# Two cross-attentions, mixture of experts, six windowed transformer layers

A Trainium2 kernel in raw Bass, and a series of changes to it. Each change is traced through the code, then its result is given.

The kernel keeps the activations of 16 batches in SBUF as `X` and `Y` and runs each attention as 64 units, four per batch. `Pipeline` gives PE, ACT, DVE and Pool a list of stages with a skew: in slot `c` a stage works on unit `c - skew`, in the listed order, with the steady part in a hardware loop, unrolled eight times in the attentions. PE writes matmul products and transposes into the eight banks of `bank`, ACT and DVE read them out, Pool computes norm factors, and SP issues loads, the copies of values between partitions, and the stores. Each stage increments a semaphore of its own, and consumers wait for a count built by `upto`, which adds `CREDIT` to the number of finished units or batches. Most work buffers have two slots chosen by unit or batch parity, and the waits on consumers' counts protect their reuse.

## The inputs

The reference program's inputs, by name, type and shape:

~~~text
x: float32 [16, 128, 128]
ctx_1024: float32 [16, 128, 128]
L0_xattn_w_q: float32 [128, 128]
L0_xattn_b_q: float32 [128]
L0_xattn_w_k: float32 [128, 128]
L0_xattn_b_k: float32 [128]
L0_xattn_w_v: float32 [128, 128]
L0_xattn_b_v: float32 [128]
L0_xattn_w_out: float32 [128, 128]
L0_xattn_b_out: float32 [128]
L0_ffn_router_w: float32 [16, 128]
L0_ffn_router_b: float32 [16]
L0_ffn_expert_w: float32 [16, 128, 128]
L1_xattn_gamma_x: float32 [128]
L1_xattn_beta_x: float32 [128]
L1_xattn_gamma_l: float32 [128]
L1_xattn_beta_l: float32 [128]
L1_xattn_Wq: float32 [128, 512]
L1_xattn_Wkv: float32 [128, 1024]
L1_xattn_Wo: float32 [512, 128]
L1_ffn_Wqkv: float32 [6, 128, 3072]
L1_ffn_q_scale: float32 [6, 64]
L1_ffn_k_scale: float32 [6, 64]
L1_ffn_Wo: float32 [6, 1024, 128]
L1_ffn_ln_g: float32 [6, 128]
L1_ffn_ln_b: float32 [6, 128]
L1_ffn_W1: float32 [6, 128, 682]
L1_ffn_b1: float32 [6, 682]
L1_ffn_W2: float32 [6, 341, 128]
L1_ffn_b2: float32 [6, 128]
~~~

## The kernel

This version passes the check below. Parts that the changes do not touch are left out, as marked.

~~~python
from contextlib import ExitStack
import concourse.bass as bass
from concourse import mybir
F32 = mybir.dt.float32
BF16 = mybir.dt.bfloat16
F32R = mybir.dt.float32r
ALU = mybir.AluOpType
ACT = mybir.ActivationFunctionType
AX = mybir.AxisListType
B, S, D = 16, 128, 128
HALF = D // 2
UNITS = 4 * B
UNROLL = 8
LN_EPS = 1e-5
CREDIT = 1
A_HEADS, A_DIM = 16, 8
EXPERTS, TOP_K, MOE_EPS = 16, 6, 1e-10
C_HEADS, C_DIM = 8, 64
C_INNER = C_HEADS * C_DIM
LAYERS, L_HEADS, L_DIM, WINDOW = 6, 16, 64, 32
L_INNER = L_HEADS * L_DIM
W_CHUNKS = 3 * L_INNER // 512
BAND = 2 * WINDOW
WINDOWS = S // WINDOW
PIECES = ((0, 1), (2, 3, 4), (5,))
FF = int(D * 4 * 2 / 3)
CHUNKS = [(c, min(128, FF - c)) for c in range(0, FF, 128)]
QK_SCALE = 8.0
MASKED = -1e30
K_IDENT, K_SHIFT, K_COS, K_SIN, K_COST, K_SINT, K_HEAD = 0, 128, 256, 384, 512, 640, 768
K_ALL = K_HEAD + A_HEADS
class Pipeline:
    def __init__(self, eng, stages, units, unroll, per_batch):
        self.eng, self.stages, self.units, self.unroll, self.per_batch = eng, stages, units, unroll, per_batch
        self.depth = max(skew for skew, _ in stages)
        assert self.depth <= unroll and units % unroll == 0 and unroll % per_batch == 0
    def slot(self, first_unit, first_batch, c):
        for skew, fn in self.stages:
            k = c - skew
            if isinstance(first_unit, int) and not 0 <= first_unit + k < self.units:
                continue
            fn(first_unit + k, first_batch + k // self.per_batch, k % self.unroll)
    def start(self, *slots):
        for c in slots:
            self.slot(0, 0, c)
    def steady(self):
        with self.eng.Fori(1, self.units // self.unroll) as i:
            for c in range(self.unroll):
                self.slot(i * self.unroll, i * (self.unroll // self.per_batch), c)
    def finish(self, *slots):
        for c in slots:
            self.slot(self.units, self.units // self.per_batch, c)
def drive(eng, stages, units, unroll, per_batch):
    pipe = Pipeline(eng, stages, units, unroll, per_batch)
    pipe.start(*range(unroll))
    pipe.steady()
    pipe.finish(*range(pipe.depth))
def build(nc, t, out):
    with ExitStack() as ctx:
        def sb(name, shape, dt=F32):
            return ctx.enter_context(nc.sbuf_tensor(name, shape, dt))
        def sem(name):
            return ctx.enter_context(nc.semaphore(name))
        def upto(before, n):
            return before + (max(n, 0) if isinstance(n, int) else n) + CREDIT
        bank = ctx.enter_context(nc.psum_tensor("bank", [128, 8, 512], F32))
        X = sb("X", [128, B, D])
        Y = sb("Y", [128, B, D])
        early = sb("early", [128, 2 * B * D])
        CTX = early[:, 0:B * D].rearrange("p (b n) -> p b n", n=D)
# ... lines 71 to 78 left out
        cbf = sb("cbf", [128, 384], BF16)
        ident_bf, mask_bf = cbf[:, 0:128], cbf[:, 128:384]
        minus_half = sb("minus_half", [128, 8])
        l_mask = sb("l_mask", [128, 2 * BAND], BF16)
        sm = sb("sm", [128, 2, 512])
        prob = sb("prob", [128, 2, 512])
# ... lines 85 to 106 left out
        xcT = sb("xcT", [128, 2, 2, 128])
        stash = sb("stash", [128, 2 * 2 * 4 * 2 * (L_DIM + 1)])
        a_km = stash[:, 0:1024].rearrange("p (k h n) -> p k h n", k=2, h=4)
        l_v2, l_v3 = (stash[:, 1040 * k:1040 * (k + 1)].rearrange("p (b u r n) -> p b u r n", b=2, u=4, r=2)
# ... lines 111 to 180 left out
        def stage_sems(prefix, names):
            made = {n: sem(prefix + n) for n in names.split()}
            stage_all.extend(made.values())
            return made
        core = "s_done peaked sub_done exp_done turned probT_done pv_done rsum_done o_done "
        a = stage_sems("a_", core + "stats ln_stat pool_ln ln_rstd n_done x_turned xT_done proj qk_done v_done "
                 "km_done o_turned oT_done out_done biased res_done")
# ... lines 188 to 197 left out
        block = ctx.enter_context(nc.Block())
        def apart(eng):
            eng.sem_inc(passed[eng.engine], 1)
        def one(t3, b):
            return t3[:, bass.ds(b, 1), :].rearrange("p a n -> p (a n)")
        @block.sync
        def _(sp):
# ... lines 205 to 225 left out
            for w in range(WINDOWS):
                first = max(w - 1, 0) * WINDOW
                rows = slice(w * WINDOW, (w + 1) * WINDOW)
                for p in range(2):
                    sp.dma_start(l_mask[rows, p * BAND:(p + 1) * BAND],
                                 t["const_bf"][rows, 128 + first:128 + first + BAND]).then_inc(ld_mask, 16)
            for k, n in enumerate(("gamma_x", "beta_x", "gamma_l", "beta_l")):
                sp.dma_start(c_g[:, k:k + 1], t["L1_xattn_" + n].rearrange("(p a) -> p a", a=1)).then_inc(ld_c, 16)
# ... lines 234 to 236 left out
            sp.wait_ge(c["n1_done"], upto(0, B))
            def layer(name, ly):
                x = t["L1_ffn_" + name]
                v = x[bass.ds(ly, 1)]
                return v.rearrange("a b c -> (a b) c") if len(x.shape) == 3 else v.rearrange("a b -> (a b)")
            def load_projections(ly):
                sp.dma_start(l_raw, layer("Wqkv", ly)).then_inc(ld_raw, 16)
            def load_output(ly):
                sp.dma_start(l_wo[:], layer("Wo", ly).rearrange("(c p) n -> p c n", p=128)).then_inc(ld_lw, 16)
            def load_feed_forward(ly):
                sp.dma_start(f_w1[:], layer("W1", ly)).then_inc(ld_fw, 16)
                full = FF // 128 * 128
                sp.dma_start(f_w2[:, 0:full // 128, :],
                             layer("W2", ly)[0:full].rearrange("(c p) n -> p c n", p=128)).then_inc(ld_fw, 16)
                sp.dma_start(f_w2[0:FF - full, full // 128, :], layer("W2", ly)[full:FF]).then_inc(ld_fw, 16)
                sp.dma_start(f_g[:, 0:1], layer("ln_g", ly).rearrange("(p a) -> p a", a=1)).then_inc(ld_fw, 16)
                sp.dma_start(f_g[:, 1:2], layer("ln_b", ly).rearrange("(p a) -> p a", a=1)).then_inc(ld_fw, 16)
                for s in range(2):
                    for k, (c0, n) in enumerate(CHUNKS):
                        sp.dma_start(f_b1[0:n, s, k:k + 1], layer("b1", ly)[s * FF + c0:s * FF + c0 + n]
                                     .rearrange("(p a) -> p a", a=1)).then_inc(ld_fw, 16)
                sp.dma_start(f_b2[:], layer("b2", ly).partition_broadcast(128)).then_inc(ld_fw, 16)
            def move_values(ub, b, k):
                sp.wait_ge(l["v_done"], upto(ub, 4 * b + 4))
                apart(sp)
                if not isinstance(b, int) or b >= 2:
                    sp.wait_ge(l["pv_done"], upto(ub, 4 * b - 4))
                    apart(sp)
                for dst, half, at in ((l_v2, 0, 32), (l_v2, 1, 32), (l_v3, 0, 64), (l_v3, 1, 0)):
                    sp.dma_start(dst[64 * half:64 * half + 64, k], l_v[at:at + 64, k, half]).then_inc(moved, 16)
            def serve_layer(ly, last):
                ub = ly * UNITS
                if not last:
                    sp.wait_ge(l["w_split"], upto(0, (ly + 1) * W_CHUNKS))
                    apart(sp)
                    load_projections(ly + 1)
                for b in range(2):
                    move_values(ub, b, b)
                with sp.Fori(1, B // 2) as i:
                    for k in range(2):
                        move_values(ub, 2 * i + k, k)
                if not last:
                    sp.wait_ge(l["out_done"], upto(0, (ly + 1) * B))
                    apart(sp)
                    load_output(ly + 1)
                    sp.wait_ge(f["y_done"], upto(0, (ly + 1) * 4))
                    apart(sp)
                    load_feed_forward(ly + 1)
            load_projections(0)
            load_output(0)
            load_feed_forward(0)
            with sp.Fori(0, LAYERS - 1) as ly:
                serve_layer(ly, False)
            serve_layer(LAYERS - 1, True)
            for g in range(4):
                sp.wait_ge(summed, g + 1)
                sp.dma_start(out[4 * g:4 * g + 4].rearrange("b s d -> s b d"), X[:, 4 * g:4 * g + 4]).then_inc(stored, 16)
            sp.wait_ge(stored, 64)
        FW_DMAS = 5 + 2 * len(CHUNKS) + 1
        @block.gpsimd
        def _(pool):
            pool.memset(minus_half[:], -0.5)
            pool.memset(a_v[:, :, :, A_DIM:], 1.0)
            pool.memset(c_v[:, :, :, :, C_DIM:], 1.0)
            pool.memset(l_v[:, :, :, :, :, L_DIM:], 1.0)
            pool.memset(m_p[:, :, EXPERTS:], -1.0)
            pool.memset(xsT[:, :, 0:1], 0.0).then_inc(preset, 1)
            pool.wait_ge(preset, 1)
            def rstd(dst, var, chain, n, done):
                apart(pool)
                pool.tensor_scalar(dst, var, LN_EPS, None, ALU.add).then_inc(chain, 1)
                pool.wait_ge(chain, upto(0, n + 1))
                pool.tensor_tensor(dst, dst, minus_half[:, 0:dst.shape[1]], ALU.pow).then_inc(done, 1)
            def a_rstd(u, b, j):
                if j % 4 == 0:
                    pool.wait_ge(a["ln_stat"], upto(0, b + 1))
                    rstd(ln_rs[:, 0:1], ln_mv[:, 0, 1:2], a["pool_ln"], b, a["ln_rstd"])
# ... lines 314 to 340 left out
            pool.wait_ge(ld_sc, 32)
            for k, at in enumerate((K_COS, K_SIN)):
                base = const[:, at:at + 2 * L_DIM]
                if k == 0:
                    v = l_sc[:]
                    ins = pool.tensor_tensor(
                        l_tab[:, :, 0].rearrange("p l q n -> p l (q n)"), v.rearrange("p l q n -> p l (q n)"),
                        base[:, None, :].broadcast_to([128, LAYERS, 2 * L_DIM]), ALU.mult)
                else:
                    for q in range(2):
                        ins = pool.tensor_tensor(
                            l_tab[:, :, 1, q].rearrange("p l (s n) -> p l s n", s=2),
                            l_sc[:, :, q].rearrange("p l (s n) -> p l s n", s=2)[:, :, ::-1, :],
                            base[:, q * L_DIM:(q + 1) * L_DIM].rearrange("p (s n) -> p s n", s=2)[:, None]
                            .broadcast_to([128, LAYERS, 2, L_DIM // 2]), ALU.mult)
            ins.then_inc(tables, 1)
            def c_rstd(u, b, j):
                if j % 4 == 0:
                    pool.wait_ge(c["ln_stat"], upto(0, b + 1))
                    rstd(ln_rs[:, 0:2], ln_mv[:, 0:2, 1], c["pool_ln"], b, c["ln_rstd"])
            def c_rstd2(u, b, j):
                if j % 4 == 0:
                    pool.wait_ge(c["ln_stat2"], upto(0, b + 1))
                    rstd(ln_rs[:, 2:3], ln_mv[:, 2, 1:2], c["pool_ln2"], b, c["ln_rstd2"])
            def y_rstd(u, b, j):
                if j % 4 == 3:
                    pool.wait_ge(c["y_stat"], upto(0, b + 1))
                    rstd(ln_rs[:, 3:4], ln_mv[:, 3, 1:2], c["y_pool"], b, c["y_rstd"])
# ... lines 369 to 399 left out
            def rest_of_layer(ly, att, nxt):
                att.steady()
                att.finish(0)
                feed_forward(ly)
                if nxt is not None:
                    nxt.start(*range(UNROLL))
# ... lines 406 to 414 left out
        def _(pe):
# ... lines 416 to 447 left out
            def a_scores(u, b, j):
                pe.wait_ge(a["km_done"], upto(0, u + 1))
                pe.wait_ge(a["qk_done"], upto(0, b + 1))
                pe.wait_ge(a["sub_done"], upto(0, u - 1))
                pe.matmul(bank[:, 3 + j % 2, :], a_q[:, j // 4], a_km[:, j % 2].rearrange("p h n -> p (h n)"),
                          start=True, stop=True).then_inc(a["s_done"], 1)
            def a_pv(u, b, j):
                pe.wait_ge(a["probT_done"], upto(0, u + 1))
                pe.wait_ge(a["v_done"], upto(0, b + 1))
                pe.wait_ge(a["o_done"], upto(0, u))
                for h in range(4):
                    w = A_DIM + 1
# ... lines 460 to 462 left out
            def a_turn_o(u, b, j):
                if j % 4 == 3:
                    pe.wait_ge(a["o_done"], upto(0, u + 1))
                    pe.wait_ge(a["res_done"], upto(0, b))
                    pe.transpose(bank[:, 7, 0:128], a_o[:, j // 4], ident).then_inc(a["o_turned"], 1)
            def a_output(u, b, j):
                if j % 4 == 3:
                    pe.wait_ge(a["oT_done"], upto(0, b + 1))
                    pe.matmul(bank[:, 7, 128:256], a_oT[:, j // 4], waT[:, 3], start=True, stop=True)\
                      .then_inc(a["out_done"], 1)
            drive(pe, [(2, a_turn_x), (6, lambda u, b, j: turn(a, 0, u, j)), (4, a_scores), (8, a_turn_o), (7, a_pv),
                       (8, a_output), (2, a_project)], UNITS, UNROLL, 4)
            def m_logits(g):
                pe.wait_ge(m["xT_done"], upto(0, g + 1))
                for b in range(4 * g, 4 * g + 4):
                    ins = pe.matmul(bank[:, 0, b * EXPERTS:(b + 1) * EXPERTS], m_xT[:, b], rwT[:], start=True,
                                    stop=True)
                ins.then_inc(m["logits"], 1)
# ... lines 481 to 490 left out
            def m_experts(u, b, j):
                pe.wait_ge(m["x_copied"], upto(0, b + 1))
                for q in range(4):
# ... lines 494 to 497 left out
                    ins = pe.matmul(bank[:, 4 * j + q, :], m_x[:, j],
                                    ew[:, 4 * q:4 * q + 4, :].rearrange("p e n -> p (e n)"), start=True, stop=True)
                    if q == 1:
                        ins.then_inc(m["low_done"], 1)
# ... lines 502 to 511 left out
            def c_values(u, b, j):
                tile = j % 4
                if tile < 2:
                    pe.wait_ge(c["kvT_done"], upto(0, b + 1))
                    pe.wait_ge(c["v_done"], upto(0, b * 2 + tile))
                    pe.matmul(bank[:, 1, :], c_kvT[:, j // 4, tile], c_wkv[:, C_INNER:], start=True, stop=True)\
                      .then_inc(c["v_proj"], 1)
            def c_project(u, b, j):
# ... lines 520 to 523 left out
                both = c_kvT[:, k].rearrange("p t n -> p (t n)")
                pe.matmul(bank[:, 0, 0:128], c_wq[:, w], c_kvT[:, k, 1], start=True, stop=True)
                pe.matmul(bank[:, 0, 128:384], c_wkv[:, w], both, start=True, stop=True)
                pe.matmul(bank[:, 0, 384:512], c_wks[:, w], c_kvT[:, k, 0], start=True, stop=True)\
                  .then_inc(c["qk_proj"], 1)
            def c_scores(u, b, j):
                pe.wait_ge(c["evac_done"], upto(0, u + 1))
                pe.wait_ge(c["rope_done"], upto(0, u + 1))
                pe.wait_ge(c["sub_done"], upto(0, u))
                for h in range(2):
                    r = slice(64 * h, 64 * h + 64)
                    ins = pe.matmul(bank[:, 3 + h, 0:256], c_q[r, j % 2], c_k[r, j % 2], start=True, stop=True)
                ins.then_inc(c["s_done"], 1)
            def c_pv(u, b, j):
                pe.wait_ge(c["probT_done"], upto(0, u + 1))
                pe.wait_ge(c["v_done"], upto(0, b * 2 + 2))
                pe.wait_ge(c["o_done"], upto(0, u))
                w = C_DIM + 1
                for h in range(2):
# ... lines 543 to 547 left out
            def c_turn_o(u, b, j):
                pe.wait_ge(c["o_done"], upto(0, u + 1))
                pe.wait_ge(c["oT_done"], upto(0, u))
                pe.wait_ge(c["res_done"], upto(0, b))
                pe.transpose(bank[:, 7, 0:128], o[:, j % 2, 0:128], ident).then_inc(c["o_turned"], 1)
# ... lines 553 to 562 left out
            def attention(ly):
# ... lines 564 to 572 left out
                    g = j % 4
                    high, low = (w[:].rearrange("p (t n) -> p t n", t=3) for w in (w_high, w_low))
                    passes = ((0, high), (0, low), (1, high))
                    pe.wait_ge(l["x_split"], upto(bb, b + 1))
                    pe.wait_ge(l["rot_done"], upto(ub, u))
                    for n, (part, w) in enumerate(passes):
                        ins = pe.matmul(bank[:, 0, :].rearrange("p (q n) -> p q n", q=2), xs_part[:, part, j // 4],
                                        w[:, 0:2, 256 * g:256 * g + 256], start=n == 0, stop=n == 2)
                    ins.then_inc(l["qk_proj"], 1)
                    pe.wait_ge(l["v_done"], upto(ub, u))
                    for n, (part, w) in enumerate(passes):
                        ins = pe.matmul(bank[:, 1, 0:256], xs_part[:, part, j // 4], w[:, 2, 256 * g:256 * g + 256],
                                        start=n == 0, stop=n == 2)
                    ins.then_inc(l["v_proj"], 1)
                def l_turn_qk(u, b, j):
                    pe.wait_ge(l["qk_done"], upto(ub, u + 1))
                    pe.wait_ge(l["qkT_done"], upto(ub, u))
                    for n in range(4):
                        ins = pe.transpose(bank[:, 2, n * 128:(n + 1) * 128],
                                           l_qk[:, j % 2, n * 128:(n + 1) * 128], ident)
                    ins.then_inc(l["qk_turned"], 1)
                def l_turn(u, b, j):
                    pe.wait_ge(l["exp_done"], upto(ub, u + 1))
                    pe.wait_ge(l["probT_done"], upto(ub, u))
                    pe.wait_ge(l["o_done"], upto(ub, u))
                    for r in range(2):
                        ins = pe.transpose(bank[:, 5, r * 128:(r + 1) * 128], prob[:, j % 2, r * 128:(r + 1) * 128],
                                           ident)
                    ins.then_inc(l["turned"], 1)
                def l_scores(u, b, j):
                    pe.wait_ge(l["qkT_done"], upto(ub, u + 1))
                    pe.wait_ge(l["sub_done"], upto(ub, u))
                    for r in range(2):
                        pe.matmul(bank[:, 3 + r, 0:2 * BAND], ident_bf, l_mask[:], start=True, stop=False,
                                  skip_group_check=True)
                    for p in range(2):
                        for w in range(WINDOWS):
                            keys = 256 + 128 * p + max(w - 1, 0) * WINDOW
                            queries = 128 * p + w * WINDOW
                            for r in range(2):
                                rows = slice(64 * r, 64 * r + 64)
                                ins = pe.matmul(bank[w * WINDOW:(w + 1) * WINDOW, 3 + r, BAND * p:BAND * (p + 1)],
                                                l_qkT[rows, j % 2, queries:queries + WINDOW],
                                                l_qkT[rows, j % 2, keys:keys + BAND],
                                                start=False, stop=True, skip_group_check=True)
                    ins.then_inc(l["s_done"], 1)
                def l_pv(u, b, j):
                    pe.wait_ge(l["probT_done"], upto(ub, u + 1))
                    pe.wait_ge(l["o_done"], upto(ub, u))
                    if j % 4 == 0:
                        pe.wait_ge(moved, (ly * B + b + 1) * 64)
                    apart(pe)
                    k, g = j // 4, j % 4
                    values = ((l_v[:, k, 0], l_v[:, k, 0], l_v2[:, k], l_v3[:, k]),
                              (l_v3[:, k], l_v3[:, k], l_v2[:, k], l_v[:, k, 1]))
                    for r in range(2):
                        for w in range(WINDOWS):
                            for p in range(2):
                                rows = slice(64 * p, 64 * p + 64)
                                at = 256 + (L_DIM + 1) * r
                                ins = pe.matmul(bank[w * WINDOW:(w + 1) * WINDOW, 6 - p, at:at + L_DIM + 1],
                                                probT[rows, j % 2, 128 * r + w * WINDOW:128 * r + (w + 1) * WINDOW],
                                                values[p][w][rows, g, r], start=True, stop=True,
                                                skip_group_check=True)
                    ins.then_inc(l["pv_done"], 1)
                def l_turn_o(u, b, j):
                    r = j % 4
                    pe.wait_ge(l["o_done"], upto(ub, u + 1))
                    pe.wait_ge(l["oT_done"], upto(ub, u))
                    pe.wait_ge(l["res_done"], upto(bb, b))
                    turned = b + (r + 6) // 4 + 1
                    if isinstance(turned, int):
                        turned = min(turned, B)
                    pe.wait_ge(l["xs_done"], upto(bb * 2, turned * 2))
                    for p in range(2):
                        ins = pe.transpose(bank[:, 7, p * 128:(p + 1) * 128], o[:, j % 2, p * 128:(p + 1) * 128],
                                           ident)
                    ins.then_inc(l["o_turned"], 1)
                def l_output(u, b, j):
                    if j % 4 == 3:
                        pe.wait_ge(l["oT_done"], upto(ub, u + 1))
                        turned = b + 3
                        if isinstance(turned, int):
                            turned = min(turned, B)
# ... lines 657 to 660 left out
                        ins.then_inc(l["out_done"], 1)
                return Pipeline(pe, [(6, l_turn), (1, l_project), (4, l_scores), (6, l_pv), (3, l_turn_qk),
                                     (7, l_turn_o), (7, l_output), (0, l_turn_x)], UNITS, UNROLL, 4)
            def feed_forward(ly, last):
                fb, ub = ly * 4, ly * UNITS
                def f_shift(g):
# ... lines 667 to 671 left out
                    else:
                        pe.wait_ge(f["n_done"], upto(0, fb + g))
                    pe.matmul(v[:, :, 0:HALF], ident, yg[:, :, 0:HALF], start=True, stop=True)
                    pe.matmul(v[:, :, HALF:], shift_t, yg[:, :, HALF:], start=True, stop=True).then_inc(f["xs"], 1)
                def f_turn(g):
                    pe.wait_ge(f["n_done"], upto(0, fb + g + 1))
# ... lines 678 to 683 left out
                def f_hidden(g, k):
# ... lines 685 to 688 left out
                    if i == 0:
                        pe.wait_ge(l["sub_done"], upto(ub, UNITS))
                    if i == 1:
                        pe.wait_ge(l["probT_done"], upto(ub, UNITS))
                        pe.wait_ge(l["o_done"], upto(ub, UNITS))
                    at = 3 + i % 2 * 2
                    pe.matmul(bank[0:n, at, :], f_w1[:, FF + c0:FF + c0 + n], f_nT[:, g % 2], start=True, stop=True)
                    pe.matmul(bank[0:n, at + 1, :], f_w1[:, c0:c0 + n], f_nT[:, g % 2], start=True, stop=True)\
                      .then_inc(f["hidden"], 1)
                def f_out(g):
# ... lines 699 to 708 left out
                    ins.then_inc(f["out_mm"], 1)
                return f_shift, f_turn, f_hidden, f_out
            def rest_of_layer(ly, att, nxt):
                shift, turn_n, hidden, output = feed_forward(ly, nxt is None)
# ... lines 713 to 771 left out
        def _(act):
            def exp(s, base, u, j, scale):
                act.wait_ge(s["sub_done"], upto(base, u + 1))
                act.wait_ge(s["turned"], upto(base, u - 1))
                act.activation(prob[:, j % 2, :], sm[:, j % 2, :], ACT.Exp, scale=scale).then_inc(s["exp_done"], 1)
            def copy_prob(s, base, u, j):
                act.wait_ge(s["turned"], upto(base, u + 1))
                act.wait_ge(s["pv_done"], upto(base, u - 1))
                act.activation(probT[:, j % 2, :], bank[:, 5, :], ACT.Copy).then_inc(s["probT_done"], 1)
# ... lines 781 to 800 left out
            def a_copy_o(u, b, j):
                if j % 4 == 3:
                    act.wait_ge(a["o_turned"], upto(0, b + 1))
                    act.wait_ge(a["out_done"], upto(0, b))
                    act.activation(a_oT[:, j // 4], bank[:, 7, 0:128], ACT.Copy).then_inc(a["oT_done"], 1)
# ... lines 806 to 813 left out
            def m_copy_x(u, b, j):
                act.wait_ge(m["high_done"], upto(0, b - 1))
                act.activation(m_x[:, j], one(m_xT, b), ACT.Copy).then_inc(m["x_copied"], 1)
# ... lines 817 to 828 left out
            def m_exp(u, b, j):
                if isinstance(b, int) and b == 0:
                    act.wait_ge(m["shifted"], upto(0, 1))
                    act.activation(m_e[:].rearrange("p b e -> p (b e)"), m_lg[:].rearrange("p b e -> p (b e)"), ACT.Exp)\
                       .then_inc(m["exp_done"], 1)
# ... lines 834 to 860 left out
            def c_copy_o(u, b, j):
                act.wait_ge(c["o_turned"], upto(0, u + 1))
                act.wait_ge(c["out_done"], upto(0, b))
                act.activation(c_oT[:, j // 4, j % 4], bank[:, 7, 0:128], ACT.Copy).then_inc(c["oT_done"], 1)
# ... lines 865 to 869 left out
            def attention(ly):
# ... lines 871 to 881 left out
                def l_exp(u, b, j):
                    act.wait_ge(l["sub_done"], upto(ub, u + 1))
                    act.wait_ge(l["turned"], upto(ub, u - 1))
                    act.activation(prob[:, j % 2, 0:4 * BAND], sm[:, j % 2, 0:4 * BAND], ACT.Exp, scale=QK_SCALE)\
                       .then_inc(l["exp_done"], 1)
                def l_copy_prob(u, b, j):
                    act.wait_ge(l["turned"], upto(ub, u + 1))
                    act.wait_ge(l["pv_done"], upto(ub, u - 1))
                    act.activation(probT[:, j % 2, 0:256], bank[:, 5, 0:256], ACT.Copy).then_inc(l["probT_done"], 1)
# ... lines 891 to 896 left out
                def l_square(u, b, j):
                    act.wait_ge(l["qk_proj"], upto(ub, u + 1))
                    act.wait_ge(l["ss_done"], upto(ub, u))
                    act.activation(l_sq[:], bank[:, 0, :], ACT.Square).then_inc(l["sq_done"], 1)
                def l_copy_qk(u, b, j):
                    act.wait_ge(l["qk_turned"], upto(ub, u + 1))
                    act.wait_ge(l["s_done"], upto(ub, u - 1))
                    act.activation(l_qkT[:, j % 2], bank[:, 2, :], ACT.Copy).then_inc(l["qkT_done"], 1)
# ... lines 905 to 914 left out
                def f_copy_n(g):
                    act.wait_ge(f["turned"], upto(0, fb + g + 1))
                    act.wait_ge(f["hidden"], upto(ly * 12, 3 * (g - 1)))
                    act.activation(f_nT[:, g % 2], bank[:, 2, :], ACT.Identity, bias=f_g[:, 1:2],
                                   scale=f_g[:, 0:1]).then_inc(f["nT_done"], 1)
# ... lines 920 to 956 left out
            def high_weights(ly, piece):
                at = slice(512 * piece, 512 * piece + 512)
                act.activation(w_high[:, at], l_raw[:, at], ACT.Copy).then_inc(l["w_high_done"], 1)
            first = attention(0)
            second.finish(0)
# ... lines 962 to 975 left out
        def _(dve):
            def normalise(dst, src, k, done):
                dve.tensor_scalar(dst, src, ln_mv[:, k, 0:1], ln_rs[:, k:k + 1], ALU.subtract, ALU.mult)\
                   .then_inc(done, 1)
            def find_peaks(s, base, u, j, scores, blocks):
                dve.wait_ge(s["s_done"], upto(base, u + 1))
                dve.tensor_reduce(peak[:, j % 2, 0:blocks], scores, AX.X, ALU.max).then_inc(s["peaked"], 1)
            def subtract_peaks(s, base, u, j, scores):
                k, (_, p, q, w) = j % 2, scores.shape
                dve.wait_ge(s["exp_done"], upto(base, u - 1))
                dve.wait_ge(s["peaked"], upto(base, u + 1))
                peaks = peak[:, k, 0:p * q].rearrange("p (a b) -> p a b", a=p)[:, :, :, None]
                dve.tensor_tensor(sm[:, k, 0:p * q * w].rearrange("p (a b n) -> p a b n", a=p, b=q), scores,
                                  peaks.broadcast_to([128, p, q, w]), ALU.subtract).then_inc(s["sub_done"], 1)
            def shift_scores(s, base, u, j, scores, blocks):
                find_peaks(s, base, u, j, scores, blocks)
                subtract_peaks(s, base, u, j, scores)
            def invert_sums(s, base, u, j, heads, width):
                ov = bank[:, 6, 0:heads * (width + 1)].rearrange("p (h n) -> p h n", h=heads)
                dve.wait_ge(s["pv_done"], upto(base, u + 1))
                dve.reciprocal(rsum[:, j % 2, 0:heads], ov[:, :, width]).then_inc(s["rsum_done"], 1)
            def divide(s, base, u, j, heads, width, dst):
                ov = bank[:, 6, 0:heads * (width + 1)].rearrange("p (h n) -> p h n", h=heads)
                dve.wait_ge(s["rsum_done"], upto(base, u + 1))
                dve.tensor_tensor(dst, ov[:, :, 0:width], rsum[:, j % 2, 0:heads, None]
                                  .broadcast_to([128, heads, width]), ALU.mult).then_inc(s["o_done"], 1)
            dve.wait_ge(ld_x, 16)
            dve.wait_ge(ld_ctx, 16)
# ... lines 1004 to 1013 left out
            def a_norm(u, b, j):
                if j % 4 == 0:
                    dve.wait_ge(a["ln_rstd"], upto(0, b + 1))
                    normalise(n1[:, j // 4], one(X, b), 0, a["n_done"])
# ... lines 1018 to 1024 left out
            def a_peaks(u, b, j):
                find_peaks(a, 0, u, j, bank[:, 3 + j % 2, :].rearrange("p (a b n) -> p a b n", a=1, b=4), 4)
            def a_invert(u, b, j):
                invert_sums(a, 0, u, j, 4, A_DIM)
            def a_shift(u, b, j):
                subtract_peaks(a, 0, u, j, bank[:, 3 + j % 2, :].rearrange("p (a b n) -> p a b n", a=1, b=4))
            def a_divide(u, b, j):
                g = j % 4
                if g == 0:
                    dve.wait_ge(a["o_turned"], upto(0, b - 1))
                divide(a, 0, u, j, 4, A_DIM,
                       a_o[:, j // 4, 32 * g:32 * g + 32].rearrange("p (h n) -> p h n", n=A_DIM))
# ... lines 1037 to 1079 left out
            def link(ins):
                ins.then_inc(m["g_chain"], 1)
                linked[0] = linked[0] + 1
                dve.wait_ge(m["g_chain"], upto(0, linked[0]))
            def each(row):
                return m_row[:, row, :, None].broadcast_to([128, B, EXPERTS])
# ... lines 1086 to 1115 left out
            def m_copy_gates(u, b, j):
                dve.wait_ge(m["scaled"], upto(0, b - 1))
                dve.wait_ge(m["mixed"], upto(0, b - 1))
                dve.tensor_scalar(m_g[:, j], one(m_gate, b), 1.0, None, ALU.mult).then_inc(m["g_copied"], 1)
# ... lines 1120 to 1128 left out
            def m_residual(u, b, j):
                dve.wait_ge(m["summed"], upto(0, b + 1))
                dve.tensor_tensor(one(X, b), one(X, b), m_acc[:, j], ALU.add).then_inc(m["res_done"], 1)
# ... lines 1132 to 1134 left out
            def c_stats(u, b, j):
                if j % 4 == 0:
                    dve.bn_stats(ln_st[:, 0], one(X, b))
                    dve.bn_stats(ln_st[:, 1], one(CTX, b)).then_inc(c["stats"], 1)
                    dve.wait_ge(c["stats"], upto(0, b + 1))
                    apart(dve)
                    dve.bn_aggr(ln_mv[:, 0], ln_st[:, 0])
                    dve.bn_aggr(ln_mv[:, 1], ln_st[:, 1]).then_inc(c["ln_stat"], 1)
            def c_norm(u, b, j):
                if j % 4 == 0:
# ... lines 1145 to 1152 left out
                    dve.wait_ge(c["stats2"], upto(0, b + 1))
                    apart(dve)
                    dve.bn_aggr(ln_mv[:, 2], ln_st[:, 2]).then_inc(c["ln_stat2"], 1)
            def c_norm2(u, b, j):
                if j % 4 == 0:
                    dve.wait_ge(c["ln_rstd2"], upto(0, b + 1))
                    normalise(n2[:, j // 4], n1[:, j // 4], 2, c["n_done"])
# ... lines 1160 to 1167 left out
            def c_shift(u, b, j):
                shift_scores(c, 0, u, j, bank[:, 3:5, 0:256].rearrange("p a (b n) -> p a b n", b=1), 2)
            def c_divide(u, b, j):
                dve.wait_ge(c["o_turned"], upto(0, u - 1))
                invert_sums(c, 0, u, j, 2, C_DIM)
                divide(c, 0, u, j, 2, C_DIM, o[:, j % 2, 0:128].rearrange("p (h n) -> p h n", n=C_DIM))
            def c_residual(u, b, j):
                if j % 4 == 3:
# ... lines 1176 to 1182 left out
                    dve.wait_ge(c["y_stats"], upto(0, b + 1))
                    apart(dve)
                    dve.bn_aggr(ln_mv[:, 3], ln_st[:, 3]).then_inc(c["y_stat"], 1)
            def y_norm(u, b, j):
                if j % 4 == 3:
                    dve.wait_ge(c["y_rstd"], upto(0, b + 1))
                    normalise(one(Y, b), c_x[:, j // 4], 3, c["y_done"])
# ... lines 1190 to 1193 left out
            def attention(ly):
                ub, bb = ly * UNITS, ly * B
                def table(k):
                    return l_tab[:, bass.ds(ly, 1), k].rearrange("p a q n -> p (a q) n")
                def l_copy_in(u, b, j):
                    if j % 4 == 0:
                        dve.wait_ge(l["x_turned"], upto(bb, b - 1))
                        dve.tensor_scalar(xin[:, j // 4], one(Y, b), 1.0, None, ALU.mult).then_inc(l["xin_done"], 1)
                def l_split_x(u, b, j):
                    if j % 4 == 0:
                        k = j // 4
                        dve.wait_ge(l["x_high_done"], upto(bb, b + 1))
                        dve.tensor_tensor(xs_part[:, 1, k], xsT[:, k], xs_part[:, 0, k].bitcast(F32), ALU.subtract)\
                           .then_inc(l["x_split"], 1)
                def l_rotate(u, b, j):
                    k = j % 2
                    dve.wait_ge(l["add_done"], upto(ub, u - 1))
                    dve.wait_ge(l["sq_done"], upto(ub, u + 1))
                    shape = [128, 2, 4, L_DIM]
                    dve.tensor_tensor(l_rot[:, k, 0].rearrange("p (q h n) -> p q h n", q=2, h=4),
                                      bank[:, 0, :].rearrange("p (q h n) -> p q h n", q=2, h=4),
                                      table(0)[:, :, None, :].broadcast_to(shape), ALU.mult)
                    shape = [128, 2, 4, 2, L_DIM // 2]
                    dve.tensor_tensor(
                        l_rot[:, k, 1].rearrange("p (q h s n) -> p q h s n", q=2, h=4, s=2),
                        bank[:, 0, :].rearrange("p (q h s n) -> p q h s n", q=2, h=4, s=2)[:, :, :, ::-1, :],
                        table(1).rearrange("p q (s n) -> p q s n", s=2)[:, :, None].broadcast_to(shape),
                        ALU.mult).then_inc(l["rot_done"], 1)
                def l_sum_squares(u, b, j):
                    k = j % 2
                    dve.wait_ge(l["sq_done"], upto(ub, u + 1))
                    dve.wait_ge(l["rn_done"], upto(ub, u - 1))
                    dve.tensor_reduce(l_ss[:, k], l_sq[:].rearrange("p (h n) -> p h n", n=L_DIM), AX.X, ALU.add)\
                       .then_inc(l["ss_done"], 1)
                scores = bank[:, 3:5, 0:2 * BAND].rearrange("p a (b n) -> p a b n", b=2)
                def l_peaks(u, b, j):
                    find_peaks(l, ub, u, j, scores, 4)
                def l_floor(u, b, j):
                    dve.wait_ge(l["ss_done"], upto(ub, u + 1))
                    apart(dve)
                    dve.tensor_scalar(l_ss[:, j % 2], l_ss[:, j % 2], 1e-24, None, ALU.max).then_inc(l["floored"], 1)
                def l_shift(u, b, j):
                    subtract_peaks(l, ub, u, j, scores)
                def l_divide(u, b, j):
                    ov = bank[:, 5:7, 256:256 + 2 * (L_DIM + 1)].rearrange("p a (r n) -> p a r n", r=2)
                    sums = rsum[:, j % 2, 0:4].rearrange("p (a r) -> p a r", a=2)
                    dve.wait_ge(l["o_turned"], upto(ub, u - 1))
                    dve.wait_ge(l["pv_done"], upto(ub, u + 1))
                    dve.reciprocal(sums, ov[:, :, :, L_DIM]).then_inc(l["rsum_done"], 1)
                    dve.wait_ge(l["rsum_done"], upto(ub, u + 1))
                    dve.tensor_tensor(o[:, j % 2].rearrange("p (a r n) -> p a r n", a=2, r=2)[:, ::-1],
                                      ov[:, :, :, 0:L_DIM],
                                      sums[:, :, :, None].broadcast_to([128, 2, 2, L_DIM]), ALU.mult)\
                       .then_inc(l["o_done"], 1)
                def l_residual(u, b, j):
                    if j % 4 == 3:
                        dve.wait_ge(l["out_done"], upto(bb, b + 1))
                        dve.tensor_tensor(one(Y, b), one(Y, b), bank[:, 7, 256:384], ALU.add).then_inc(l["res_done"], 1)
                return Pipeline(dve, [(0, l_copy_in), (1, l_split_x), (2, l_floor), (1, l_rotate), (4, l_peaks),
                                      (4, l_shift), (1, l_sum_squares), (6, l_divide), (7, l_residual)],
                                UNITS, UNROLL, 4)
            def feed_forward(ly):
                fb = ly * 4
                def f_stats(g):
                    dve.wait_ge(f["xs"], upto(0, fb + g + 1))
                    v = bank[:, 1, :].rearrange("p (a n) -> p a n", a=4)
                    apart(dve)
                    for q in range(4):
                        ins = dve.bn_stats(f_st[:, q], v[:, q])
                    ins.then_inc(f["stats"], 1)
                    dve.wait_ge(f["stats"], upto(0, fb + g + 1))
                    apart(dve)
                    for q in range(4):
                        ins = dve.bn_aggr(f_mv[:, q], f_st[:, q])
# ... lines 1268 to 1283 left out
                def f_residual(g):
                    yg = Y[:, 4 * g:4 * g + 4, :].rearrange("p a n -> p (a n)")
                    dve.wait_ge(f["out_mm"], upto(0, fb + g + 1))
                    dve.wait_ge(f["yb_done"], upto(0, fb + g + 1))
                    dve.tensor_tensor(yg, yg, bank[:, 7, :], ALU.add).then_inc(f["y_done"], 1)
                return f_stats, f_norm, f_gated, f_residual
            def rest_of_layer(ly, att, nxt):
                stats, norm, gated, residual = feed_forward(ly)
# ... lines 1292 to 1332 left out
            def add_up(g):
                s = slice(4 * g, 4 * g + 4)
                dve.wait_ge(f["y_done"], upto(0, (LAYERS - 1) * 4 + g + 1))
                dve.tensor_tensor(X[:, s, :], X[:, s, :], Y[:, s, :], ALU.add).then_inc(summed, 1)
            def low_weights(ly, piece):
                at = slice(512 * piece, 512 * piece + 512)
                dve.wait_ge(l["w_high_done"], upto(0, ly * W_CHUNKS + piece + 1))
                dve.tensor_tensor(w_low[:, at], l_raw[:, at], w_high[:, at].bitcast(F32), ALU.subtract)\
                   .then_inc(l["w_split"], 1)
# ... lines 1342 to 1358 left out
_INS = ["x", "ctx_1024", "L0_xattn_w_q", "L0_xattn_b_q", "L0_xattn_w_k", "L0_xattn_b_k", "L0_xattn_w_v",
# ... lines 1360 to 1363 left out
def constants():
# ... lines 1365 to 1382 left out
    const[:, K_COST:K_COST + 128] = np.tile(np.cos(freqs).T, (2, 1))
    const[:, K_SINT:K_SINT + 128] = np.tile((np.sin(freqs) * sign).T, (2, 1))
# ... lines 1385 to 1389 left out
def kernel(**inputs):
# ... lines 1391 to 1397 left out
    for name, a in given.items():
        arrays[f"in_{name}_dram"] = a
        args[name] = nc.dram_tensor(f"in_{name}_dram", a.shape, _mybir.dt.from_np(a.dtype),
                                    kind="ExternalInput").ap()
    out = nc.dram_tensor("out_0_dram", (B, S, D), F32, kind="ExternalOutput").ap()
# ... lines 1403 to 1406 left out
~~~

## The check

Each version is built for the chip and then run in the instruction-level simulator with its race detector on. The run must end, and the outputs must be finite and agree with the reference within bounds. A version can fail by a data race (a PSUM bank conflict among them), a semaphore race, a deadlock, NaN or inf, wrong values, a read of memory that it has not written, or a refusal by the build. The simulator fills memory that was never written with NaN and refuses most reads of bytes that still belong to an earlier tile.

## Change 1, to the kernel above

~~~diff
--- before.py
+++ after.py
@@ -21,6 +21,7 @@
 L_INNER = L_HEADS * L_DIM
 W_CHUNKS = 3 * L_INNER // 512
 BAND = 2 * WINDOW
+PV_AT = (256, 256)
 WINDOWS = S // WINDOW
 PIECES = ((0, 1), (2, 3, 4), (5,))
 FF = int(D * 4 * 2 / 3)
@@ -594,16 +595,16 @@
                 def l_turn(u, b, j):
                     pe.wait_ge(l["exp_done"], upto(ub, u + 1))
                     pe.wait_ge(l["probT_done"], upto(ub, u))
-                    pe.wait_ge(l["o_done"], upto(ub, u))
                     for r in range(2):
                         ins = pe.transpose(bank[:, 5, r * 128:(r + 1) * 128], prob[:, j % 2, r * 128:(r + 1) * 128],
                                            ident)
                     ins.then_inc(l["turned"], 1)
                 def l_scores(u, b, j):
                     pe.wait_ge(l["qkT_done"], upto(ub, u + 1))
-                    pe.wait_ge(l["sub_done"], upto(ub, u))
+                    pe.wait_ge(l["sub_done"], upto(ub, u - 1))
+                    at = j % 2 * 2 * BAND
                     for r in range(2):
-                        pe.matmul(bank[:, 3 + r, 0:2 * BAND], ident_bf, l_mask[:], start=True, stop=False,
+                        pe.matmul(bank[:, 3 + r, at:at + 2 * BAND], ident_bf, l_mask[:], start=True, stop=False,
                                   skip_group_check=True)
                     for p in range(2):
                         for w in range(WINDOWS):
@@ -611,7 +612,8 @@
                             queries = 128 * p + w * WINDOW
                             for r in range(2):
                                 rows = slice(64 * r, 64 * r + 64)
-                                ins = pe.matmul(bank[w * WINDOW:(w + 1) * WINDOW, 3 + r, BAND * p:BAND * (p + 1)],
+                                ins = pe.matmul(bank[w * WINDOW:(w + 1) * WINDOW, 3 + r,
+                                                     at + BAND * p:at + BAND * (p + 1)],
                                                 l_qkT[rows, j % 2, queries:queries + WINDOW],
                                                 l_qkT[rows, j % 2, keys:keys + BAND],
                                                 start=False, stop=True, skip_group_check=True)
@@ -629,7 +631,7 @@
                         for w in range(WINDOWS):
                             for p in range(2):
                                 rows = slice(64 * p, 64 * p + 64)
-                                at = 256 + (L_DIM + 1) * r
+                                at = PV_AT[p] + (L_DIM + 1) * r
                                 ins = pe.matmul(bank[w * WINDOW:(w + 1) * WINDOW, 6 - p, at:at + L_DIM + 1],
                                                 probT[rows, j % 2, 128 * r + w * WINDOW:128 * r + (w + 1) * WINDOW],
                                                 values[p][w][rows, g, r], start=True, stop=True,
@@ -1225,15 +1227,17 @@
                     dve.wait_ge(l["rn_done"], upto(ub, u - 1))
                     dve.tensor_reduce(l_ss[:, k], l_sq[:].rearrange("p (h n) -> p h n", n=L_DIM), AX.X, ALU.add)\
                        .then_inc(l["ss_done"], 1)
-                scores = bank[:, 3:5, 0:2 * BAND].rearrange("p a (b n) -> p a b n", b=2)
+                def scores(j):
+                    at = j % 2 * 2 * BAND
+                    return bank[:, 3:5, at:at + 2 * BAND].rearrange("p a (b n) -> p a b n", b=2)
                 def l_peaks(u, b, j):
-                    find_peaks(l, ub, u, j, scores, 4)
+                    find_peaks(l, ub, u, j, scores(j), 4)
                 def l_floor(u, b, j):
                     dve.wait_ge(l["ss_done"], upto(ub, u + 1))
                     apart(dve)
                     dve.tensor_scalar(l_ss[:, j % 2], l_ss[:, j % 2], 1e-24, None, ALU.max).then_inc(l["floored"], 1)
                 def l_shift(u, b, j):
-                    subtract_peaks(l, ub, u, j, scores)
+                    subtract_peaks(l, ub, u, j, scores(j))
                 def l_divide(u, b, j):
                     ov = bank[:, 5:7, 256:256 + 2 * (L_DIM + 1)].rearrange("p a (r n) -> p a r n", r=2)
                     sums = rsum[:, j % 2, 0:4].rearrange("p (a r) -> p a r", a=2)
~~~

The change alternates the score columns of banks 3 and 4 by unit parity, relaxes the `sub_done` wait in `l_scores` by one unit, and drops the `o_done` wait from `l_turn`. Two things are to be checked: whether `l_scores` may write one column range while `l_peaks` and `l_shift` read the other, and whether `l_turn` may write bank 5 while `l_divide` reads its upper columns.

`l_scores` of unit 2 waits for `l["sub_done"]` at `upto(ub, u - 1)`: `CREDIT` plus one unit, unit 0. Its mask matmuls then write columns 0 to 127 of banks 3 and 4 on all partitions, since `at` is 0. `l_peaks` of unit 1 reads columns 128 to 255 of those banks. Earlier in PE's slot 6, the projection of unit 5 waits for `rot_done` through unit 4. DVE's slot 5 runs `l_rotate` of unit 4 directly in front of `l_peaks` of unit 1, so that wait stops one instruction short.

The Trainium skill's page "PSUM — Partial Sum Buffer" says two engines on one bank and quadrant at once collide, disjoint columns included. Column parity therefore separates nothing: write and read race on bank 3.

`l_turn` writes columns 0 to 255 of bank 5, where `l_divide` reads columns 256 to 385 for the unit before. Without `o_done` that pair is unordered too, a second fault. It begins with `l_turn` of unit 1 in PE's slot 7, behind unit 2's `l_scores` in slot 6, so bank 3 is met first.

Verdict: it fails with a data race.

Result: the version failed with a data race.

~~~text
PsumBankConflict: PSUM bank conflict (core 0): PE WRITE(bank) and the earlier DVE READ(bank) both use PSUM bank 3, partitions 0-31, and nothing orders them: the earlier instruction is DVE instruction #1328 and engine PE is only synchronized with DVE instructions through #1327. Two engines may not access one 2048-byte PSUM bank within the same 32-partition quadrant at the same time, reads included and whether or not their bytes overlap (here partitions 0-127 on DVE and 0-127 on PE): the bank is one single-ported RAM per partition and the hardware does not arbitrate. On trn2 the NEFF runs to completion and NRT reports TRAINIUM_NC_ERROR_TYPE_PSUM_COLLISION (NRT_EXEC_COMPLETED_WITH_ERR, code 1004), a colliding read can return corrupted data and a colliding Activation or DVE write is mostly dropped; measured for every pairing of a PE write, an Activation read or write and a DVE read or write in one block, clean across quadrants and across banks. Order the two with a semaphore wait, or put them on different banks. (neuron-cc's scheduler fences such pairs, in a pass concourse does not run; Tile serializes the accesses to each PSUM bank.)
[cut]
~~~

## Change 2, to the kernel above

~~~diff
--- before.py
+++ after.py
@@ -1225,15 +1225,17 @@
                     dve.wait_ge(l["rn_done"], upto(ub, u - 1))
                     dve.tensor_reduce(l_ss[:, k], l_sq[:].rearrange("p (h n) -> p h n", n=L_DIM), AX.X, ALU.add)\
                        .then_inc(l["ss_done"], 1)
-                scores = bank[:, 3:5, 0:2 * BAND].rearrange("p a (b n) -> p a b n", b=2)
+                def scores(j):
+                    at = j % 2 * 2 * BAND
+                    return bank[:, 3:5, at:at + 2 * BAND].rearrange("p a (b n) -> p a b n", b=2)
                 def l_peaks(u, b, j):
-                    find_peaks(l, ub, u, j, scores, 4)
+                    find_peaks(l, ub, u, j, scores(j), 4)
                 def l_floor(u, b, j):
                     dve.wait_ge(l["ss_done"], upto(ub, u + 1))
                     apart(dve)
                     dve.tensor_scalar(l_ss[:, j % 2], l_ss[:, j % 2], 1e-24, None, ALU.max).then_inc(l["floored"], 1)
                 def l_shift(u, b, j):
-                    subtract_peaks(l, ub, u, j, scores)
+                    subtract_peaks(l, ub, u, j, scores(j))
                 def l_divide(u, b, j):
                     ov = bank[:, 5:7, 256:256 + 2 * (L_DIM + 1)].rearrange("p a (r n) -> p a r n", r=2)
                     sums = rsum[:, j % 2, 0:4].rearrange("p (a r) -> p a r", a=2)
~~~

The change makes `scores` a function of `j`, so that `l_peaks` and `l_shift` read columns 0 to 127 or 128 to 255 of banks 3 and 4 by unit parity. Two things are to be checked: whether `l_scores` writes, for each `j`, the columns that `scores(j)` names, and whether its wait on `sub_done` covers every read of the columns it overwrites.

`l_scores` writes the mask to `bank[:, 3 + r, 0:2 * BAND]` and the products to `BAND * p:BAND * (p + 1)`. `BAND` is 64, so every unit writes columns 0 to 127 of banks 3 and 4, whatever `j` is. `scores(j)` begins at `j % 2 * 2 * BAND`: 0 for even `j`, 128 for odd. In 32 of a layer's 64 units `l_peaks` and `l_shift` therefore read columns 128 to 255. Those hold older data, because `c_scores` wrote `bank[:, 3 + h, 0:256]` and `f_hidden` writes all columns of `bank[0:n, at, :]`. The products of an odd unit go unread.

The `sub_done` wait stands at `upto(ub, u)`, the subtraction of unit `u - 1`. That subtraction waits for `peaked` of its own unit, so the count stands behind both reads, and no read is overtaken.

What breaks is the values. In odd units `l_exp` takes numbers unrelated to the unit's queries and keys. Their own peak has been subtracted, so the exponentials stay finite, but two of every four head groups get wrong weights, and `l_residual` adds the consequence to `Y`.

Verdict: it gives wrong values.

Result: the version gave wrong values.

~~~text
output 0 (16, 128, 128): relative error 1.935e-01 (under 2e-2 is asked for); farthest at (3, 0, 60): -16.36751365661621 for -6.341219902038574
~~~

## Change 3, to the kernel above

This one passes the check and is taken as given; a later change starts from it.

~~~diff
--- before.py
+++ after.py
@@ -258,17 +258,14 @@
                 sp.dma_start(f_b2[:], layer("b2", ly).partition_broadcast(128)).then_inc(ld_fw, 16)
             def move_values(ub, b, k):
                 sp.wait_ge(l["v_done"], upto(ub, 4 * b + 4))
-                apart(sp)
                 if not isinstance(b, int) or b >= 2:
                     sp.wait_ge(l["pv_done"], upto(ub, 4 * b - 4))
-                    apart(sp)
                 for dst, half, at in ((l_v2, 0, 32), (l_v2, 1, 32), (l_v3, 0, 64), (l_v3, 1, 0)):
                     sp.dma_start(dst[64 * half:64 * half + 64, k], l_v[at:at + 64, k, half]).then_inc(moved, 16)
             def serve_layer(ly, last):
                 ub = ly * UNITS
                 if not last:
                     sp.wait_ge(l["w_split"], upto(0, (ly + 1) * W_CHUNKS))
-                    apart(sp)
                     load_projections(ly + 1)
                 for b in range(2):
                     move_values(ub, b, b)
~~~

## Change 4, on top of change 3

~~~diff
--- before.py
+++ after.py
@@ -258,14 +258,17 @@
                 sp.dma_start(f_b2[:], layer("b2", ly).partition_broadcast(128)).then_inc(ld_fw, 16)
             def move_values(ub, b, k):
                 sp.wait_ge(l["v_done"], upto(ub, 4 * b + 4))
+                apart(sp)
                 if not isinstance(b, int) or b >= 2:
                     sp.wait_ge(l["pv_done"], upto(ub, 4 * b - 4))
+                    apart(sp)
                 for dst, half, at in ((l_v2, 0, 32), (l_v2, 1, 32), (l_v3, 0, 64), (l_v3, 1, 0)):
                     sp.dma_start(dst[64 * half:64 * half + 64, k], l_v[at:at + 64, k, half]).then_inc(moved, 16)
             def serve_layer(ly, last):
                 ub = ly * UNITS
                 if not last:
                     sp.wait_ge(l["w_split"], upto(0, (ly + 1) * W_CHUNKS))
+                    apart(sp)
                     load_projections(ly + 1)
                 for b in range(2):
                     move_values(ub, b, b)
@@ -274,10 +277,8 @@
                         move_values(ub, 2 * i + k, k)
                 if not last:
                     sp.wait_ge(l["out_done"], upto(0, (ly + 1) * B))
-                    apart(sp)
                     load_output(ly + 1)
                     sp.wait_ge(f["y_done"], upto(0, (ly + 1) * 4))
-                    apart(sp)
                     load_feed_forward(ly + 1)
             load_projections(0)
             load_output(0)
@@ -591,7 +592,6 @@
                 def l_turn(u, b, j):
                     pe.wait_ge(l["exp_done"], upto(ub, u + 1))
                     pe.wait_ge(l["probT_done"], upto(ub, u))
-                    pe.wait_ge(l["o_done"], upto(ub, u))
                     for r in range(2):
                         ins = pe.transpose(bank[:, 5, r * 128:(r + 1) * 128], prob[:, j % 2, r * 128:(r + 1) * 128],
                                            ident)
~~~

The change restores three `apart(sp)` calls, removes those after the `out_done` and `y_done` waits in `serve_layer`, and drops the `o_done` wait from `l_turn`. Two things are to be checked: whether those waits alone hold back `load_output` and `load_feed_forward`, and whether the transposes of `l_turn` into bank 5 need no ordering against the reads of that bank by `l_divide`.

`l_output` runs where `j % 4 == 3`, so `out_done` grows by 16 per layer, the count that `upto(0, (ly + 1) * B)` asks for. `f_residual` increments `y_done` four times per layer, each behind `out_mm` and `yb_done`, matching `upto(0, (ly + 1) * 4)`. SP's sequencer takes a wait before it dispatches a DMA, so `load_output` and `load_feed_forward` stay behind these counts without `apart(sp)`.

`l_turn` of unit 1, in PE's slot 7, writes columns 0 to 255 of bank 5. It waits for `exp_done` through unit 1 and `probT_done` through unit 0. `l_divide` of unit 0, in DVE's slot 6, reads columns 256 to 385 of that bank once `pv_done` reports unit 0. Of DVE, the exponential of unit 1 waits for `l_shift` in slot 5, and ACT produces `probT_done` of unit 0 before `l_pv` of unit 0.

Neither wait follows the division. PE can go on from `l_pv` to these transposes while the reciprocal reads. The Trainium skill's page "PSUM — Partial Sum Buffer" counts that as a collision on one bank and quadrant, though the columns differ.

Verdict: it fails with a data race.

Result: the version failed with a data race.

~~~text
PsumBankConflict: PSUM bank conflict (core 0): DVE READ(bank) and the earlier PE WRITE(bank) both use PSUM bank 5, partitions 0-31, and nothing orders them: the earlier instruction is PE instruction #1941 and engine DVE is only synchronized with PE instructions through #1935. Two engines may not access one 2048-byte PSUM bank within the same 32-partition quadrant at the same time, reads included and whether or not their bytes overlap (here partitions 0-127 on PE and 0-127 on DVE): the bank is one single-ported RAM per partition and the hardware does not arbitrate. On trn2 the NEFF runs to completion and NRT reports TRAINIUM_NC_ERROR_TYPE_PSUM_COLLISION (NRT_EXEC_COMPLETED_WITH_ERR, code 1004), a colliding read can return corrupted data and a colliding Activation or DVE write is mostly dropped; measured for every pairing of a PE write, an Activation read or write and a DVE read or write in one block, clean across quadrants and across banks. Order the two with a semaphore wait, or put them on different banks. (neuron-cc's scheduler fences such pairs, in a pass concourse does not run; Tile serializes the accesses to each PSUM bank.)
[cut]
~~~

## Change 5, to the kernel above

~~~diff
--- before.py
+++ after.py
@@ -258,10 +258,9 @@
                 sp.dma_start(f_b2[:], layer("b2", ly).partition_broadcast(128)).then_inc(ld_fw, 16)
             def move_values(ub, b, k):
                 sp.wait_ge(l["v_done"], upto(ub, 4 * b + 4))
-                apart(sp)
                 if not isinstance(b, int) or b >= 2:
                     sp.wait_ge(l["pv_done"], upto(ub, 4 * b - 4))
-                    apart(sp)
+                apart(sp)
                 for dst, half, at in ((l_v2, 0, 32), (l_v2, 1, 32), (l_v3, 0, 64), (l_v3, 1, 0)):
                     sp.dma_start(dst[64 * half:64 * half + 64, k], l_v[at:at + 64, k, half]).then_inc(moved, 16)
             def serve_layer(ly, last):
~~~

The change replaces the two `apart(sp)` calls in `move_values`, one after each wait, with a single call after both waits. Two things are to be checked: whether the waits on `v_done` and `pv_done`, now adjacent, build and both complete before the four DMAs start, and whether nothing in the kernel depends on how often `passed` is incremented.

For `b` 0 and 1, given as Python integers, `move_values` has the single wait on `v_done`; in the `Fori` it adds the wait on `pv_done` at `upto(ub, 4 * b - 4)`. Two adjacent waits with thresholds in `ly` also stand in `l_scores`, on `qkT_done` and `sub_done`, so the pair is a form the kernel already builds. A wait is taken on the issuing sequencer before a DMA is dispatched. SP passes `v_done`, then `pv_done`, then the one `apart(sp)`, and only then issues the four copies into `l_v2` and `l_v3`.

`apart` is one line, `eng.sem_inc(passed[eng.engine], 1)`, and no printed line waits on `passed`. A layer makes 2 + 14 = 16 calls of `move_values`; SP's entry used to grow by 16 + 14 = 30 in them and now grows by 16. The reader of the copies is `l_pv`, and its line is `pe.wait_ge(moved, (ly * B + b + 1) * 64)`. Four DMAs of 16 still give 64 per batch. The waits on `v_done` and `pv_done` keep their thresholds, so the order into and out of the routine rests on counts that the diff leaves alone.

Verdict: it passes the check.

Result: the version passed the check.
